# A change to a kernel

A Trainium2 kernel in Tile for eight cores. Each change is traced through the code before it is run; then its result is given, and at the end why.

## The inputs

From the reference program:

~~~python
kernel_name = 'mk_adaln_d1_jaxref_r8_c0a7a7'
~~~

The reference program's inputs, by name, type and shape, before any split over the cores:

~~~text
L0_attn_qkv: bfloat16 [4, 512, 256]
L0_attn_in_proj: bfloat16 [768, 256]
L0_attn_in_proj_bias: bfloat16 [768]
L0_attn_out_w: bfloat16 [256, 256]
L0_attn_out_b: bfloat16 [256]
L0_attn_alibi_slopes: bfloat16 [16]
L0_ffn_gate_w: bfloat16 [8, 256]
L0_ffn_w1: bfloat16 [704, 256]
L0_ffn_w3: bfloat16 [704, 256]
L0_ffn_w2: bfloat16 [256, 704]
L0_ffn_a1: bfloat16 [8, 16, 256]
L0_ffn_b1: bfloat16 [8, 704, 16]
L0_ffn_a3: bfloat16 [8, 16, 256]
L0_ffn_b3: bfloat16 [8, 704, 16]
L0_ffn_a2: bfloat16 [8, 16, 704]
L0_ffn_b2: bfloat16 [8, 256, 16]
L0_c: bfloat16 [4, 256]
L0_wmod: bfloat16 [256, 1536]
~~~

## The kernel

This version passes the check below.

~~~python
import ml_dtypes
import numpy as np
from concourse import bass, mybir
F = mybir.dt.float32
B = mybir.dt.bfloat16
U = mybir.dt.uint32
ALU = mybir.AluOpType
AF = mybir.ActivationFunctionType
NEG = -1.0e30
NEG2 = -1.0e18
SAFE = 1.0
AX = mybir.AxisListType
ET = mybir.EngineType
I = mybir.dt.int32
NWARM, NW2 = 7, 6
HINT_AT = 3
F1 = 4
W4, W5, W6 = 0, 15, 8
def input_shard_spec():
    return {
        "L0_attn_qkv": (("core_a", "core_b"), None, None),
        "L0_c": (("core_a", "core_b"), None),
    }
def _bf(a):
    return np.ascontiguousarray(a).astype(ml_dtypes.bfloat16)
def _tables():
    i = np.arange(128)
    kq = np.zeros((2, 36, 768), np.float32)
    aug = np.zeros((36, 2, 16, 32), np.float32)
    order = ((0, 1, 2, 3), (1, 0, 3, 2))
    for h in range(2):
        kq[h, 0, :] = 1.0
        for s in range(4):
            kq[h, 32, s * 128 : s * 128 + 128] = 128 * order[h][s]
            kq[h, 33, s * 128 : s * 128 + 128] = i
            if s % 2 == 0:
                q0 = 512 + s * 64
                kq[h, 32, q0 : q0 + 128] = 128 * order[h][s]
                kq[h, 33, q0 : q0 + 128] = i
        kq[h, 34, 512:640] = 1.0
        kq[h, 35, 512:768] = 1.0
        if h == 0:
            kq[h, 34, 128:256] = NEG2
            kq[h, 35, 384:512] = NEG2
    aug[32, 0, :, 18] = -1.0
    aug[33, 0, :, 19] = -1.0
    aug[32, 1, :, 16] = 1.0
    aug[33, 1, :, 17] = 1.0
    aug[34, :, :, 20] = 1.0
    aug[35, :, :, 21] = 1.0
    eidx = np.broadcast_to((np.arange(128) // 16).astype(np.float32)[None, :], (128, 128))
    ones_eo = np.zeros((128, 2, 32), np.float32)
    ones_eo[:, 0, :16] = 1.0
    ones_eo[:, 1, 16:] = 1.0
    sel = np.zeros((128, 2, 128), np.float32)
    hi = np.float32(_bf(np.float32(1e-10)))
    for p in range(2):
        sel[16 * p :: 32, p, :] = hi
        sel[16 * p + 1 :: 32, p, :] = np.float32(1e-10) - hi
    tab = np.concatenate([eidx, ones_eo.reshape(128, 64), sel.reshape(128, 256)], axis=1)
    return _bf(kq), _bf(aug.reshape(36, 1024)), _bf(tab)
def kernel(tc, ins, outs):
    with tc.sbuf_pool(name="sb", bufs=1) as sb, tc.sbuf_pool(name="wk", bufs=2) as wk, tc.psum_pool(
        name="ps", bufs=1
    ) as ps:
        with tc.manual_schedule():
            _body(tc, ins, outs, sb, wk, ps)
def _body(tc, ins, outs, sb, wk, ps):
    nc = tc.nc
    out = outs[0]
    x = ins["L0_attn_qkv"]
    in_proj = ins["L0_attn_in_proj"]
    pbias = ins["L0_attn_in_proj_bias"]
    out_w = ins["L0_attn_out_w"]
    out_b = ins["L0_attn_out_b"]
    slopes = ins["L0_attn_alibi_slopes"]
    gate_w = ins["L0_ffn_gate_w"]
    w1, w3, w2 = ins["L0_ffn_w1"], ins["L0_ffn_w3"], ins["L0_ffn_w2"]
    a1, b1 = ins["L0_ffn_a1"], ins["L0_ffn_b1"]
    a3, b3 = ins["L0_ffn_a3"], ins["L0_ffn_b3"]
    a2, b2 = ins["L0_ffn_a2"], ins["L0_ffn_b2"]
    cin, wmod = ins["L0_c"], ins["L0_wmod"]
    kq_np, aug_np, tab_np = _tables()
    kq_d = nc.inline_tensor(kq_np, name="kq_tab")
    aug_d = nc.inline_tensor(aug_np, name="aug_tab")
    tab_d = nc.inline_tensor(tab_np, name="misc_tab")
    PE, ACT, DVE, POOL = nc.tensor, nc.scalar, nc.vector, nc.gpsimd
    nm = [0]
    slow = {}
    fixed = {}
    def view(base, shape, dt):
        v = base[:] if len(base.shape) == 2 else base[:].rearrange("p a x -> p (a x)")
        if dt != F:
            v = v.bitcast(dt)
        n = int(np.prod(shape[1:]))
        v = v[0 : shape[0], 0:n]
        names = "abcd"[: len(shape) - 1]
        if len(names) == 1:
            return v
        return v.rearrange(
            f"p ({' '.join(names)}) -> p {' '.join(names)}", **{k: shape[1 + i] for i, k in enumerate(names[:-1])}
        )
    def b2t(shape, dt=F):
        if fixed:
            fixed["n2"] += 1
            return view(fixed["b2"][fixed["n2"] % len(fixed["b2"])], shape, dt)
        nm[0] += 1
        return ps.tile(shape, dt, name=f"pb{nm[0]}", tag="b2", bufs=3)
    def b1t(shape, dt=F):
        if fixed:
            fixed["n1"] += 1
            return view(fixed["b1"][fixed["n1"] % 2], shape, dt)
        nm[0] += 1
        return ps.tile(shape, dt, name=f"pa{nm[0]}", tag="b1", bufs=2)
    def T(shape, name, dt=B):
        return sb.tile(shape, dt, name=name)
    def mm(o, lhsT, rhs, start, stop):
        PE.matmul(o, lhsT=lhsT, rhs=rhs, start=start, stop=stop, skip_group_check=True)
    xt = T([128, 4, 256], "xt")
    kq = T([128, 768], "kq")
    augt = T([128, 2, 16, 32], "augt")
    ipn = T([128, 6, 256], "ipn")
    wvT = T([128, 2, 256], "wvT")
    wp = T([128, 2, 2, 16, 32], "wp")
    vp = T([128, 4, 8, 96], "vp")
    zero = T([128, 512], "zero")
    epsc = T([128, 1], "epsc", F)
    lim = T([128, 2], "lim", F)
    POOL.memset(lim[:, 0:1], 1.0e-19)
    POOL.memset(lim[:, 1:2], 10.0)
    ident = T([128, 128], "ident")
    identf = T([128, 128], "identf", F)
    caus = T([128, 128], "caus")
    DVE.memset(zero[:], 0.0)
    DVE.memset(epsc[:], 1e-5)
    DVE.memset(wp[:], 0.0)
    DVE.memset(vp[:], 0.0)
    hh = nc.sync.partition_id() % 2
    xv = x[0].rearrange("(a i) d -> a i d", i=128)
    for s, tix in enumerate((hh, 1 - hh, 2 + hh, 3 - hh)):
        nc.sync.dma_start(out=xt[:, s], in_=xv[bass.ds(tix, 1)][0])
    ACT.dma_start(out=ipn[:], in_=in_proj.rearrange("(b p) d -> p b d", p=128))
    c_col = T([128, 2], "c_col")
    ACT.dma_start(out=c_col[:], in_=cin[0].rearrange("(k p) -> p k", p=128))
    wm = T([128, 2, 1536], "wm")
    wmv = wmod.rearrange("(k p) n -> p k n", p=128)
    ACT.preload_act_table_set("natural_log_exp_and_others")
    ACT.dma_start(out=wm[:, :, 0:512], in_=wmv[:, :, 0:512])
    POOL.affine_select(
        out=ident[:], in_=zero[:, 0:128], compare_op=ALU.not_equal, fill=1.0, base=0,
        pattern=[[-1, 128]], channel_multiplier=1,
    )
    POOL.memset(augt[:], 0.0)
    POOL.memset(kq[:], 0.0)
    POOL.dma_start(out=augt[0:36].rearrange("p a b c -> p (a b c)"), in_=aug_d[:, :])
    prow = T([1, 768], "prow")
    srow = T([1, 16], "srow")
    orow = T([1, 256], "orow")
    POOL.dma_start(out=prow[:], in_=pbias[None, :])
    POOL.dma_start(out=srow[:], in_=slopes[None, :])
    vb = T([128, 256], "vb")
    POOL.dma_start(out=vb[:], in_=pbias[None, 512:768].to_broadcast([128, 256]))
    nc.sync.dma_start(out=kq[0:36, :], in_=kq_d[bass.ds(hh, 1)][0])
    POOL.affine_select(
        out=caus[:], in_=zero[:, 0:128], compare_op=ALU.is_ge, fill=NEG, base=0,
        pattern=[[1, 128]], channel_multiplier=-1,
    )
    tab = T([128, 448], "tab")
    nc.sync.dma_start(out=tab[:], in_=tab_d[:, :])
    nc.sync.dma_start(out=wm[:, :, 512:1536], in_=wmv[:, :, 512:1536])
    bn_ = {}
    for nme, bt in (("b1", b1), ("b3", b3)):
        bn_[nme] = T([64, 8, 11, 16], nme + "n")
        nc.sync.dma_start(out=bn_[nme][:], in_=bt.rearrange("e (p c) r -> p e c r", c=11))
    b2n = T([64, 8, 4, 16], "b2n")
    nc.sync.dma_start(out=b2n[:], in_=b2.rearrange("e (p c) r -> p e c r", c=4))
    gwn = T([8, 256], "gwn")
    nc.sync.dma_start(out=orow[:], in_=out_b[None, :])
    nc.sync.dma_start(out=gwn[:], in_=gate_w[:, :])
    owT = T([128, 2, 256], "owT")
    w1T = T([128, 2, 704], "w1T")
    w3T = T([128, 2, 704], "w3T")
    a1T = T([128, 2, 128], "a1T")
    a3T = T([128, 2, 128], "a3T")
    w2T = T([128, 6, 256], "w2T")
    a2T = T([128, 6, 128], "a2T")
    FS = [min(f * 128, 576) for f in range(6)]
    for c in range(2):
        nc.sync.dma_start(out=owT[:, c, :], in_=out_w[:, c * 128 : (c + 1) * 128], transpose=True)
    for c in range(2):
        nc.sync.dma_start(out=w1T[:, c, :], in_=w1[:, c * 128 : (c + 1) * 128], transpose=True)
        nc.sync.dma_start(out=w3T[:, c, :], in_=w3[:, c * 128 : (c + 1) * 128], transpose=True)
    for c in range(2):
        for a, aT in ((a1, a1T), (a3, a3T)):
            nc.sync.dma_start(
                out=aT[:, c, :], in_=a.rearrange("e r d -> (e r) d")[:, c * 128 : (c + 1) * 128], transpose=True
            )
    for f, f0 in enumerate(FS):
        nc.sync.dma_start(out=w2T[:, f, :], in_=w2[:, f0 : f0 + 128], transpose=True)
        nc.sync.dma_start(
            out=a2T[:, f, :], in_=a2.rearrange("e r f -> (e r) f")[:, f0 : f0 + 128], transpose=True
        )
    av_ = augt[0:1].rearrange("p s (par a) x -> p s par a x", par=2)
    for s, c0 in ((0, 16), (1, 18)):
        for k in range(2):
            POOL.tensor_scalar(
                av_[:, s, :, :, c0 + k], srow[:].rearrange("p (a par) -> p par a", par=2), 4.0, None, ALU.mult
            )
    for s in range(2):
        POOL.tensor_copy(
            av_[:, s, :, :, 0:16],
            prow[:, s * 256 : s * 256 + 256].rearrange("p (a par d) -> p par a d", par=2, d=16),
        )
    def warm(n, w=512):
        wu = view(fixed["b2"][1], [128, 512], F) if fixed else b2t([128, 512])
        for _ in range(n):
            mm(wu[:, 0:w], zero[:, 0:128], zero[:, 0:w], True, True)
    warm(NWARM)
    pw = b1t([128, 2, 512], B)
    for c in range(2):
        for b_ in range(4):
            PE.transpose(pw[:, c, b_ * 128 : b_ * 128 + 128], ipn[:, b_, c * 128 : c * 128 + 128], ident[:])
    pv = b1t([128, 2, 256], B)
    for c in range(2):
        for b_ in range(2):
            PE.transpose(pv[:, c, b_ * 128 : b_ * 128 + 128], ipn[:, 4 + b_, c * 128 : c * 128 + 128], ident[:])
    warm(NW2)
    en = T([128, 2], "en", F)
    rs = T([128, 2], "rs", F)
    sc = T([128, 2], "sc")
    scb = T([128, 2, 128], "scb")
    st = T([128, 4, 6], "st", F)
    mv = T([128, 4, 2], "mv", F)
    lnv = T([128, 4], "lnv", F)
    rstd = T([128, 4], "rstd", F)
    xn = T([128, 4, 256], "xn")
    modc = T([128, 8], "modc", F)
    def mod_cols(dst0, m0, bank=None):
        p = view(bank, [128, 4], F) if bank is not None else b1t([128, 4])
        for m in range(2):
            for c in range(2):
                for k in range(2):
                    o = (m0 + m) * 256 + c * 128
                    mm(p[:, m * 2 + c : m * 2 + c + 1], wm[:, k, o : o + 128], sc[:, k : k + 1], k == 0, k == 1)
        DVE.tensor_copy(modc[:, dst0 : dst0 + 2], p[:, 0:2])
        DVE.tensor_scalar(modc[:, dst0 + 2 : dst0 + 4], p[:, 2:4], 1.0, None, ALU.add)
    def stats(k):
        DVE.bn_stats(st[:, k, :], xt[:, k, :])
        DVE.bn_aggr(mv[:, k, :], st[:, k, :])
    def rstds(k0):
        ACT.activation(lnv[:, k0 : k0 + 2], mv[:, k0 : k0 + 2, 1], AF.Ln, bias=epsc[:])
        ACT.activation(rstd[:, k0 : k0 + 2], lnv[:, k0 : k0 + 2], AF.Exp, scale=-0.5)
    def xnorm(k):
        DVE.tensor_scalar(xn[:, k, :], xt[:, k, :], mv[:, k, 0:1], rstd[:, k : k + 1], ALU.subtract, ALU.mult)
    def wpcopy(eng, c, s_):
        eng(
            wp[:, c, s_].rearrange("p (par a) x -> p par a x", par=2)[:, :, :, 0:16],
            pw[:, c, s_ * 256 : s_ * 256 + 256].rearrange("p (a par d) -> p par a d", par=2, d=16),
        )
    ACT.activation(en[:], c_col[:], AF.Exp, scale=-1.0)
    for s_ in (1, 0):
        wpcopy(ACT.copy, 0, s_)
        wpcopy(ACT.copy, 1, s_)
    ACT.copy(wvT[:], pv[:])
    stats(0)
    stats(1)
    rstds(0)
    DVE.tensor_scalar(en[:], en[:], 1.0, None, ALU.add)
    stats(2)
    DVE.reciprocal(rs[:], en[:])
    stats(3)
    rstds(2)
    DVE.tensor_tensor(out=sc[:], in0=rs[:], in1=c_col[:], op=ALU.mult)
    xnorm(0)
    xnorm(1)
    mod_cols(0, 0)
    xnorm(2)
    xnorm(3)
    DVE.tensor_copy(scb[:], sc[:].unsqueeze(2).to_broadcast([128, 2, 128]))
    DVE.tensor_copy(identf[:], ident[:])
    kqT = T([128, 4, 768], "kqT")
    kT, qT = kqT[:, :, 0:512], kqT[:, :, 512:768]
    hT = T([128, 2, 512], "hT")
    hq = hT[:].rearrange("p c (t o i) -> p c t o i", t=2, o=2)
    GO = [0, 1, 2, 3]
    KQ = {}
    def kq_aug(g):
        KQ[g] = b2t([128, 2, 512])
        ws = slice(g * 4, g * 4 + 4)
        mm(KQ[g][:, 0], augt[:, 1, ws, :].rearrange("p a x -> p (a x)"), kq[:, 0:512], True, False)
        mm(KQ[g][:, 1, 0:256], augt[:, 0, ws, :].rearrange("p a x -> p (a x)"), kq[:, 512:768], True, False)
    def xpose(k):
        for c in range(2):
            PE.transpose(pT[c][:, k * 128 : (k + 1) * 128], xn[:, k, c * 128 : (c + 1) * 128], ident[:])
    pT = [b1t([128, 512], B) for _ in range(2)]
    xpose(0)
    xpose(1)
    kq_aug(0)
    kq_aug(2)
    xpose(2)
    xpose(3)
    kq_aug(1)
    DVE.tensor_scalar(hT[:, 0, :], pT[0][:], modc[:, 2:3], modc[:, 0:1], ALU.mult, ALU.add)
    ACT.activation(hT[:, 1, :], pT[1][:], AF.Identity, scale=modc[:, 3:4], bias=modc[:, 1:2])
    ZS = b1t([128, 2, 256])
    AV = b1t([128, 2, 256])
    def kqv(gi, g):
        ws = slice(g * 4, g * 4 + 4)
        p, p2 = KQ[g][:, 0], KQ[g][:, 1, 0:256]
        for c in range(2):
            mm(p, wp[:, c, 1, ws, :].rearrange("p a x -> p (a x)"), hT[:, c, :], False, c == 1)
        for c in range(2):
            mm(p2, wp[:, c, 0, ws, :].rearrange("p a x -> p (a x)"), hq[:, c, :, 0, :], False, c == 1)
        src = KQ[g][:].rearrange("p a x -> p (a x)")
        (ACT.copy if gi == 0 else DVE.tensor_copy)(kqT[:, g, :], src[:, 0:768])
    def vproj(t):
        p3 = view((ZS, AV)[t % 2], [128, 256], F)
        for c in range(2):
            mm(p3, hT[:, c, t * 128 : (t + 1) * 128], wvT[:, c, :], c == 0, c == 1)
        DVE.tensor_tensor(
            out=vp[:, t].rearrange("p a (two y) -> p a two y", y=48)[:, :, :, 0:16],
            in0=p3.rearrange("p (a two y) -> p a two y", two=2, y=16),
            in1=vb[:].rearrange("p (a two y) -> p a two y", two=2, y=16), op=ALU.add,
        )
    attT = [T([128, 2, 128], f"attT{t}") for t in range(2)]
    hold = {}
    uid = [0]
    zsb = T([128, 2, 256], "zsb")
    def score(dst, u, e, par, kb, qs, start):
        G, jj = u
        j = 2 * jj + e
        mm(
            dst, kT[32 * j : 32 * j + 32, par * 2 + G, kb * 128 : (kb + 1) * 128],
            qT[32 * j : 32 * j + 32, par * 2 + G, qs], start, False,
        )
    def score_a(u, par):
        if par == 0:
            uid[0] += 1
            EA = wk.tile([128, 2, 2, 2, 256], B, name=f"EA{uid[0]}", tag="EA", bufs=3)
            EC = wk.tile([128, 2, 2, 2, 128], B, name=f"EC{uid[0]}", tag="EC", bufs=3)
            hold[u] = [EA, EC]
        A = b2t([128, 2, 2, 256])
        for kb in range(2):
            for e in range(2):
                score(A[:, e, kb, :], u, e, par, kb, slice(0, 256), kb == 0)
        for e in range(2):
            mm(A[:, e, 0, 0:128], ident[:], caus[:], False, True)
        if slow:
            for e in range(2):
                i = (par * 2 + u[0]) * 4 + 2 * u[1] + e
                for kb in range(2):
                    for t in range(2):
                        mm(A[:, e, kb, t * 128 : t * 128 + 128], slow["ones"][:], slow["dg"][:, t, i, :], False, True)
        ACT.activation(hold[u][0][:, par], A[:], AF.Exp, scale=0.25)
    def score_c(u):
        C = b2t([128, 2, 2, 2, 128])
        for par in range(2):
            for kb in range(2):
                for e in range(2):
                    score(C[:, e, par, kb, :], u, e, par, 2 + kb, slice(128, 256), par == 0 and kb == 0)
        for e in range(2):
            mm(C[:, e, :, 0, :], ident[:], caus[:].unsqueeze(1).to_broadcast([128, 2, 128]), False, True)
        if slow:
            for e in range(2):
                for par in range(2):
                    i = (par * 2 + u[0]) * 4 + 2 * u[1] + e
                    for kb in range(2):
                        mm(C[:, e, par, kb, :], slow["ones"][:], slow["dg"][:, 1, i, :], False, True)
        return C
    def exp_c(u, C):
        ACT.activation(hold[u][1][:], C[:], AF.Exp, scale=0.25)
    def zsum(u):
        G, jj = u
        EA, EC = hold[u]
        for par in range(2):
            for kb in range(4):
                for e in range(2):
                    r = slice(64 * jj + 32 * e, 64 * jj + 32 * e + 32)
                    rhs = EA[:, par, e, kb, :] if kb < 2 else EC[:, e, par, kb - 2, :]
                    mm(
                        ZS[r, G, slice(0, 256) if kb < 2 else slice(128, 256)],
                        tab[:, 128 + 32 * par : 160 + 32 * par], rhs, G == 0 and par == 0 and kb == 0, False,
                    )
                    yield
    def zcopy(u):
        G, jj = u
        r = slice(64 * jj, 64 * jj + 64)
        ACT.activation(zsb[r, G, :], ZS[r, G, :], AF.Copy, accum_out=acc[r, G : G + 1])
    def zbc(u):
        G, jj = u
        uid[0] += 1
        p = b2t([128, 2, 2, 256])
        for par in range(2):
            for e in range(2):
                r = slice(64 * jj + 32 * e, 64 * jj + 32 * e + 32)
                mm(p[:, e, par, :], tab[r, 192 + 128 * par : 320 + 128 * par], zsb[r, G, :], par == 0, par == 1)
        EA, EC = hold[G, jj]
        XA = wk.tile([128, 2, 2, 2, 256], B, name=f"XA{uid[0]}", tag="XA")
        XC = wk.tile([128, 2, 2, 2, 128], B, name=f"XC{uid[0]}", tag="XC")
        late = u in U4[2:] and not slow
        cc = []
        for par in range(2):
            cp = wk.tile([128, 2, 256], B, name=f"cc{par}{uid[0]}", tag=f"cc{par}")
            cc.append(cp)
            on_act = u == U4[3] or (late and par == 1)
            (ACT.copy if on_act else DVE.tensor_copy)(cp[:], p[:, :, par, :])
        for par in range(2):
            DVE.tensor_tensor(
                out=XA[:, par], in0=EA[:, par], in1=cc[par][:].unsqueeze(2).to_broadcast([128, 2, 2, 256]), op=ALU.max
            )
            args = (
                XC[:, :, par], EC[:, :, par], cc[par][:, :, 128:256].unsqueeze(2).to_broadcast([128, 2, 2, 128])
            )
            if late and (u == U4[2] or par == 0):
                o_, a_, b_ = (v.bitcast(mybir.dt.int16) for v in args)
                POOL.tensor_tensor(out=o_, in0=a_, in1=b_, op=ALU.max)
            else:
                DVE.tensor_tensor(out=args[0], in0=args[1], in1=args[2], op=ALU.max)
        hold[G, jj] += [XA, XC, cc]
    def avs(u):
        G, jj = u
        EA, EC, XA, XC, cc = hold.pop((G, jj))
        for par in range(2):
            blk = slice(32 * par, 32 * par + 32)
            for kb in range(5):
                for e in range(2):
                    j = 2 * jj + e
                    r = slice(32 * j, 32 * j + 32)
                    if kb == 4:
                        mm(AV[r, G, 0:128], v23[:, G * 4 + j, blk], cc[par][:, e, 0:128], False, par == 1)
                        yield
                        continue
                    rx = XA[:, par, e, kb, :] if kb < 2 else XC[:, e, par, kb - 2, :]
                    mm(
                        AV[r, G, slice(0, 256) if kb < 2 else slice(128, 256)], vp[:, kb, G * 4 + j, blk], rx,
                        G == 0 and par == 0 and kb == 0, False,
                    )
                    yield
    acc = T([128, 3], "acc", F)
    rzs = {}
    def recip():
        uid[0] += 1
        lz = wk.tile([128, 2, 256], F, name=f"lz{uid[0]}", tag="lz")
        rz = wk.tile([128, 2, 256], F, name=f"rz{uid[0]}", tag="rz")
        ACT.activation(lz[:], ZS[:], AF.Ln)
        ACT.activation(rz[:], lz[:], AF.Exp, scale=-1.0)
        rzs["rz"] = rz
    def norm(t):
        z = slice(t * 128, t * 128 + 128)
        DVE.tensor_tensor(out=attT[t][:], in0=AV[:, :, z], in1=rzs["rz"][:, :, z], op=ALU.mult)
    def run(*gens):
        gens = list(gens)
        while gens:
            for g_ in list(gens):
                for _ in range(2):
                    if next(g_, 0) == 0:
                        gens.remove(g_)
                        break
    lowp = {}
    def low_layout(nme, fill):
        bT[nme] = T([128, 704], nme + "T")
        p = lowp[nme] = b2t([128, 11, 64], B)
        flat = p[:].rearrange("p c i -> p (c i)").bitcast(F)
        for _ in range(fill):
            mm(flat, zero[:, 0:128], zero[:, 0:352], True, True)
        for c in range(11):
            PE.transpose(p[:, c, :], bq[nme][:, c].rearrange("p e r -> p (e r)"), ident[0:64, 0:64])
    def low_evac(nme, copy):
        copy(bT[nme][:].rearrange("p (i c) -> p i c", c=11), lowp[nme][:].rearrange("p c i -> p i c"))
    U4 = [(0, 0), (1, 0), (0, 1), (1, 1)]
    DISP = {e_: 0 for e_ in (ET.PE, ET.Activation, ET.DVE)}
    kqv(0, 0)
    kqv(1, 2)
    vproj(0)
    score_a(U4[0], 0)
    score_a(U4[0], 1)
    kqv(2, 1)
    vproj(1)
    kq_aug(3)
    kqv(3, 3)
    Cn = score_c(U4[0])
    exp_c(U4[0], Cn)
    vproj(2)
    score_a(U4[1], 0)
    vproj(3)
    bT = {}
    bq = {}
    for nme in ("b1", "b3"):
        bq[nme] = T([64, 11, 8, 16], nme + "q")
        POOL.tensor_copy(bq[nme][:], bn_[nme][:].rearrange("p e c r -> p c e r"))
    b2q = T([64, 4, 8, 16], "b2q")
    POOL.tensor_copy(b2q[:], b2n[:].rearrange("p e c r -> p c e r"))
    v23 = T([128, 8, 96], "v23")
    POOL.tensor_tensor(out=v23[:], in0=vp[:, 2], in1=vp[:, 3], op=ALU.add)
    gg = T([128, 2, 256], "gg", F)
    gs = T([128, 2, 256], "gs", F)
    def gates():
        p = AV
        for n, m in ((0, 2), (1, 5)):
            for k in range(2):
                mm(p[:, n], scb[:, k, :], wm[:, k, m * 256 : m * 256 + 256], n == 0 and k == 0, n == 1 and k == 1)
        DVE.tensor_copy(gs[:], p[:])
    sg = T([128, 2, 256], "sg", F)
    raw = T([128, 2, 256], "raw", F)
    owg = T([128, 2, 256], "owg")
    org = T([1, 256], "org")
    def gates2():
        POOL.tensor_scalar(sg[:], gs[:], 0.0, 0.5, ALU.is_ge, ALU.subtract)
        POOL.tensor_tensor(out=raw[:], in0=gs[:], in1=sg[:], op=ALU.mult)
        POOL.tensor_scalar(raw[:], raw[:], 0.125, 4.0, ALU.max, ALU.mult)
        POOL.tensor_tensor(out=gg[:], in0=sg[:], in1=raw[:], op=ALU.mult)
        POOL.tensor_tensor(
            out=owg[:], in0=owT[:], in1=gg[:, 0:1, :].to_broadcast([128, 2, 256]), op=ALU.mult
        )
        POOL.tensor_tensor(out=org[:], in0=orow[:], in1=gg[0:1, 0, :], op=ALU.mult)
    for n, u in enumerate(U4):
        nxt = U4[n + 1] if n < 3 else None
        if nxt:
            score_a(nxt, 1)
        if n >= 2:
            run(avs(U4[n - 2]), zsum(u))
        else:
            run(zsum(u))
        if nxt:
            Cn = score_c(nxt)
        zcopy(u)
        if nxt:
            exp_c(nxt, Cn)
        if n == 0:
            gates()
            gates2()
        if n == 1:
            mod_cols(4, 3, AV)
        if n == HINT_AT:
            tc.switch_hint(DISP, 2, label="smx")
        zbc(u)
        if n < 2:
            score_a(U4[n + 2], 0)
        if n == 3:
            pxb = b2t([128, 2, 512])
            px = pxb[:, :, 0:256]
            for t in range(2):
                mm(px[:, t], ident[:], xt[:, 2 * t, :], True, False)
                mm(px[:, t], kq[0:1, 0:128], org[:], False, False)
            low_ = T([128, 512], "lowz")
            ACT.activation(low_[:], ZS[:].rearrange("p g q -> p (g q)"), AF.Exp, scale=-(2.0**61), accum_out=acc[:, 2:3])
            recip()
            low_layout("b1", F1)
            low_layout("b3", 0)
            low_evac("b1", ACT.copy)
            low_evac("b3", ACT.copy)
            run(avs(U4[2]))
            fl = pxb[0:1, 0, 256:257]
            for i in range(3):
                mm(fl, acc[:, i : i + 1], lim[:, i // 2 : i // 2 + 1], False, i == 2)
            safe = T([1, 1], "safe", I)
            DVE.tensor_scalar(safe[:], fl, SAFE, 0.0, ALU.is_le, ALU.is_equal)
            run(avs(U4[3]))
    b2r = T([128, 256], "b2r")
    gT = T([128, 2, 8], "gT", F)
    p = b2t([128, 272], B)
    for c in range(2):
        PE.transpose(p[:, 256 + 8 * c : 264 + 8 * c], gwn[:, c * 128 : (c + 1) * 128], ident[0:8, 0:8])
    for c in range(4):
        PE.transpose(p[:, c * 64 : c * 64 + 64], b2q[:, c].rearrange("p e r -> p (e r)"), ident[0:64, 0:64])
    ACT.copy(gT[:], p[:, 256:272].rearrange("p (c e) -> p c e", c=2))
    ACT.copy(
        b2r[:].rearrange("p (i c) -> p i c", c=4), p[:, 0:256].rearrange("p (c i) -> p i c", c=4)
    )
    POOL.memset(w2T[0:64, 5, :], 0.0)
    POOL.memset(a2T[0:64, 5, :], 0.0)
    w2g = T([128, 6, 256], "w2g")
    b2g = T([128, 256], "b2g")
    POOL.tensor_tensor(out=b2g[:], in0=b2r[:], in1=gg[:, 1, :], op=ALU.mult)
    POOL.tensor_tensor(
        out=w2g[:], in0=w2T[:], in1=gg[:, 1:2, :].to_broadcast([128, 6, 256]), op=ALU.mult
    )
    bad = nc.values_load(safe[:], engines=(ET.PE, ET.Activation, ET.DVE), min_val=0, max_val=1)
    x2 = T([128, 2, 256], "x2", F)
    st2 = T([128, 2, 6], "st2", F)
    mv2 = T([128, 2, 2], "mv2", F)
    lnv2 = T([128, 2], "lnv2", F)
    rstd2 = T([128, 2], "rstd2", F)
    xn2 = [T([128, 256], f"xn2{t}", F) for t in range(2)]
    h2f = [T([128, 2, 128], f"h2f{t}", F) for t in range(2)]
    h2T = [T([128, 2, 128], f"h2T{t}") for t in range(2)]
    mxs = T([128, 2, 16], "mxs", F)
    dg = T([128, 2, 16, 128], "dg")
    ones = T([128, 128], "ones")
    def attention_exact():
        DVE.memset(ones[:], 1.0)
        slow.update(ones=ones, dg=dg)
        fixed.update(b2=bufs2, n2=0)
        for g in range(4):
            for j in range(4):
                Sq = b2t([128, 2, 512])
                r = slice(32 * j, 32 * j + 32)
                for t in range(2):
                    nk = 256 * (t + 1)
                    mm(Sq[:, t, 0:nk], qT[r, g, t * 128 : t * 128 + 128], kT[r, g, 0:nk], True, False)
                for t in range(2):
                    mm(Sq[:, t, t * 256 : t * 256 + 128], caus[:], ident[:], False, True)
                for t in range(2):
                    i = g * 4 + j
                    DVE.tensor_reduce(
                        out=mxs[:, t, i : i + 1], in_=Sq[:, t, 0 : 256 * (t + 1)], axis=AX.X, op=ALU.max
                    )
                    DVE.tensor_scalar(dg[:, t, i, :], ident[:], mxs[:, t, i : i + 1], -1.0, ALU.mult, ALU.mult)
        for u in U4:
            score_a(u, 0)
            score_a(u, 1)
            Cn = score_c(u)
            exp_c(u, Cn)
            run(zsum(u))
            zcopy(u)
            zbc(u)
            run(avs(u))
        recip()
        slow.clear()
        for t in range(2):
            mm(px[:, t], ident[:], xt[:, 2 * t, :], True, False)
            mm(px[:, t], kq[0:1, 0:128], org[:], False, False)
    def project():
        norm(0)
        norm(1)
        for t in range(2):
            for G in range(2):
                mm(px[:, t], attT[t][:, G, :], owg[:, G, :], False, G == 1)
        warm(W5, 256)
        for t in range(2):
            DVE.bn_stats(st2[:, t, :], px[:, t])
            DVE.bn_aggr(mv2[:, t, :], st2[:, t, :])
            ACT.activation(lnv2[:, t : t + 1], mv2[:, t, 1:2], AF.Ln, bias=epsc[:])
            ACT.activation(rstd2[:, t : t + 1], lnv2[:, t : t + 1], AF.Exp, scale=-0.5)
        hp = [v[:, 0, :].rearrange("p (c i) -> p c i", c=2) for v in (ZS, AV)]
        for t in range(2):
            DVE.tensor_scalar(xn2[t][:], px[:, t], mv2[:, t, 0:1], rstd2[:, t : t + 1], ALU.subtract, ALU.mult)
            for c in range(2):
                PE.transpose(hp[t][:, c, :], xn2[t][:, c * 128 : (c + 1) * 128], identf[:])
        for t in range(2):
            for c in range(2):
                ACT.activation(
                    h2f[t][:, c, :], hp[t][:, c, :], AF.Identity, scale=modc[:, 6 + c : 7 + c], bias=modc[:, 4 + c : 5 + c]
                )
                DVE.tensor_scalar(
                    h2T[t][:, c, :], hp[t][:, c, :], modc[:, 6 + c : 7 + c], modc[:, 4 + c : 5 + c], ALU.mult, ALU.add
                )
        ACT.preload_act_table(AF.Silu)
        warm(W6, 256)
        ACT.copy(x2[:], px)
    lg = T([128, 2, 8], "lg", F)
    mx = T([128, 2, 8], "mx", F)
    ix = T([128, 2, 8], "ix", U)
    ixf = T([128, 2, 2], "ixf", F)
    oh = T([128, 2, 2, 128], "oh")
    MT = T([128, 2, 256], "MT")
    dd = T([128, 2], "dd", F)
    th = T([128, 2], "th", F)
    rw = T([128, 2, 2], "rw", F)
    zm = T([128, 2, 2, 256], "zm")
    act = T([128, 6, 512], "act")
    z2 = T([128, 2, 256], "z2")
    MD = T([128, 256], "MD")
    bufs2 = [b2t([128, 1024]) for _ in range(2)]
    ob = [T([128, 256], f"ob{t}") for t in range(2)]
    def ffn():
        X = [b2t([128, 2, 512]), None]
        XB = b2t([128, 2, 512])
        X[1] = b2t([128, 2, 512])
        CH = ((0, 1, 2, 3), (4, 5))
        sls = {}
        bank = b1t([128, 512])
        zp = b1t([128, 2, 256])
        pg = bank[:, 256:272].rearrange("p (t e) -> p t e", t=2)
        pm = bank[:, 0:256].bitcast(B).rearrange("p (s t i) -> p s t i", s=2, t=2)
        Y0 = bank.rearrange("p (t d) -> p t d", t=2)
        z2p = zp
        def tk(s_, t):
            return slice(s_ * 256 + t * 128, s_ * 256 + t * 128 + 128)
        def grp(t, g, n):
            return X[t][:, n, :] if g == 0 else XB[:, n, t * 256 : t * 256 + 256]
        def base(t, g, n):
            wt_ = (w1T, w3T)[n]
            for i, f in enumerate(CH[g]):
                for c in range(2):
                    mm(
                        grp(t, g, n)[:, i * 128 : i * 128 + 128], wt_[:, c, FS[f] : FS[f] + 128],
                        h2T[t][:, c, :], i == 0 and c == 0 and (g == 0 or t == 0), False,
                    )
        def fin(t, g, s_):
            k = len(CH[g])
            for n, nme in enumerate(("b1", "b3")):
                for i, f in enumerate(CH[g]):
                    mm(
                        grp(t, g, n)[:, i * 128 : i * 128 + 128], bT[nme][:, FS[f] : FS[f] + 128],
                        zm[:, n, s_, t * 128 : t * 128 + 128], False, True,
                    )
            sl = wk.tile([128, 512], B, name=f"sl{t}{g}{s_}", tag="sl", bufs=3)
            ACT.activation(sl[:, 0 : k * 128], grp(t, g, 0), AF.Silu)
            sls[t, g, s_] = sl
        def mul(t, g, s_):
            k = len(CH[g])
            DVE.tensor_tensor(
                out=act[:, CH[g][0] : CH[g][0] + k, tk(s_, t)],
                in0=grp(t, g, 1).rearrange("p (a i) -> p a i", a=k),
                in1=sls.pop((t, g, s_))[:, 0 : k * 128].rearrange("p (a i) -> p a i", a=k), op=ALU.mult,
            )
        def low(t, s_):
            z = slice(t * 128, t * 128 + 128)
            for f in range(6):
                mm(z2p[:, s_, z], a2T[:, f, :], act[:, f, tk(s_, t)], f == 0 and s_ == 0 and t == 0, f == 5)
            DVE.tensor_tensor(out=z2[:, s_, z], in0=z2p[:, s_, z], in1=MT[:, s_, z], op=ALU.mult)
        def yv(t, s_):
            return Y0[:, t, :] if s_ == 0 else X[0][:, t, 0:256]
        def down(t, s_):
            for f in range(6):
                mm(yv(t, s_), act[:, f, tk(s_, t)], w2g[:, f, :], f == 0 and (s_ == 1 or t == 0), False)
        prev = [x2[:, 0, :], x2[:, 1, :]]
        def close(t, s_):
            mm(yv(t, s_), z2[:, s_, t * 128 : t * 128 + 128], b2g[:], False, True)
        def mix(t, s_):
            dst = wk.tile([128, 256], F, name=f"t1{t}", tag="t1") if s_ == 0 else ob[t]
            DVE.scalar_tensor_tensor(
                out=dst[:], in0=yv(t, s_), scalar=rw[:, s_, t : t + 1], in1=prev[t], op0=ALU.mult, op1=ALU.add
            )
            prev[t] = dst[:]
        def top2(t):
            DVE.max(mx[:, t, :], pg[:, t, :])
            DVE.max_index(ix[:, t, :], mx[:, t, :], pg[:, t, :])
        def onehot(t):
            DVE.tensor_copy(ixf[:, t, :], ix[:, t, 0:2])
            for s_ in range(2):
                DVE.tensor_scalar(oh[:, s_, t, :], tab[:, 0:128], ixf[:, t, s_ : s_ + 1], 2.0, ALU.is_equal, ALU.mult)
        def flip(t):
            for s_ in range(2):
                PE.transpose(pm[:, s_, t, :], oh[:, s_, t, :], ident[:])
        def mask0(t):
            z = slice(t * 128, t * 128 + 128)
            DVE.tensor_copy(MT[:, :, z], pm[:, :, t, :])
            DVE.tensor_tensor(
                out=zm[:, :, 0, z], in0=zp[:, :, z], in1=MT[:, 0:1, z].to_broadcast([128, 2, 128]), op=ALU.mult
            )
        def mask1(t):
            z = slice(t * 128, t * 128 + 128)
            DVE.tensor_tensor(out=MD[:, z], in0=MT[:, 1, z], in1=MT[:, 0, z], op=ALU.subtract)
            DVE.tensor_tensor(
                out=zm[:, :, 1, z], in0=zp[:, :, z], in1=MD[:, z].unsqueeze(1).to_broadcast([128, 2, 128]), op=ALU.mult
            )
        def gate(t):
            for c in range(2):
                mm(pg[:, t, :], h2f[t][:, c, :], gT[:, c, :], c == 0, c == 1)
        gate(0)
        top2(0)
        onehot(0)
        base(0, 0, 0)
        base(0, 0, 1)
        for n, aT in enumerate((a1T, a3T)):
            for t in range(2):
                for c in range(2):
                    mm(zp[:, n, t * 128 : t * 128 + 128], aT[:, c, :], h2T[t][:, c, :], n + t + c == 0, c == 1)
        flip(0)
        mask0(0)
        gate(1)
        top2(1)
        base(0, 1, 0)
        base(0, 1, 1)
        fin(0, 0, 0)
        onehot(1)
        mask1(0)
        base(1, 1, 0)
        flip(1)
        base(1, 1, 1)
        fin(0, 1, 0)
        mask0(1)
        mul(0, 0, 0)
        DVE.tensor_tensor(out=dd[:], in0=mx[:, :, 1], in1=mx[:, :, 0], op=ALU.subtract)
        ACT.activation(th[:], dd[:], AF.Tanh, scale=0.5)
        mul(0, 1, 0)
        base(1, 0, 0)
        base(1, 0, 1)
        fin(0, 0, 1)
        mask1(1)
        fin(0, 1, 1)
        fin(1, 0, 0)
        DVE.tensor_scalar(rw[:, 1, :], th[:], 0.5, 0.5, ALU.mult, ALU.add)
        DVE.tensor_scalar(rw[:, 0, :], th[:], -0.5, 0.5, ALU.mult, ALU.add)
        mul(0, 0, 1)
        mul(0, 1, 1)
        low(0, 0)
        mul(1, 0, 0)
        down(0, 0)
        fin(1, 1, 0)
        low(0, 1)
        close(0, 0)
        mix(0, 0)
        down(0, 1)
        mul(1, 1, 0)
        close(0, 1)
        mix(0, 1)
        fin(1, 0, 1)
        fin(1, 1, 1)
        mul(1, 0, 1)
        low(1, 0)
        mul(1, 1, 1)
        down(1, 0)
        close(1, 0)
        low(1, 1)
        mix(1, 0)
        down(1, 1)
        close(1, 1)
        mix(1, 1)
    for arm in tc.Switch({ET.PE: bad, ET.Activation: bad, ET.DVE: bad}, 2, hint="smx"):
        if arm == 1:
            attention_exact()
        fixed.update(b2=[bufs2[0], bufs2[1], pxb], n2=2, b1=[ZS, AV], n1=1)
        project()
        ffn()
    fixed.clear()
    every = [T([128, 8, 256], f"every{t}") for t in range(2)]
    with tc.collective(replica_groups=[list(range(8))], shared_outs=[e_[:] for e_ in every], sems=2) as cc_:
        for t in range(2):
            cc_.remote_dma_broadcast_einops(every[t][:], ob[t][:], remote_sem=cc_.sems[t], repeat="R p f -> S p R f")
        ov = out.rearrange("b (a i) d -> i b a d", i=128)
        for t in range(2):
            cc_.wait_inc(cc_.sems[t], 16, acquire=[every[t][:]])
            for b in range(4):
                (nc.sync if b % 2 == 0 or t == 0 else nc.scalar).dma_start(
                    out=ov[:, b, t * 2 : t * 2 + 2, :], in_=every[t][:, 2 * b : 2 * b + 2, :]
                )
~~~

## The check

Each version is built for the chip and then run in the instruction-level simulator with its race detector on. The run must end, and the outputs must be finite and agree with the reference within bounds. A version can fail by a data race, a semaphore race, a deadlock, NaN or inf, wrong values, a read of memory that it has not written, or a refusal by the build. The simulator fills memory that was never written with NaN and refuses most reads of bytes that still belong to an earlier tile. Tile gives a tile its slot at its first write; tiles of one tag take their slots in the order in which the code first writes them, while other ready work may be reordered; a deadlock over slots is found when the kernel is built.

## Change 1, to the kernel above

~~~diff
--- before.py
+++ after.py
@@ -12,10 +12,10 @@
 AX = mybir.AxisListType
 ET = mybir.EngineType
 I = mybir.dt.int32
-NWARM, NW2 = 7, 6
+NWARM, NW2, WW = 28, 24, 128
 HINT_AT = 3
 F1 = 4
-W4, W5, W6 = 0, 15, 8
+W5, W6 = 9, 4
 def input_shard_spec():
     return {
         "L0_attn_qkv": (("core_a", "core_b"), None, None),
@@ -211,7 +211,7 @@
             av_[:, s, :, :, 0:16],
             prow[:, s * 256 : s * 256 + 256].rearrange("p (a par d) -> p par a d", par=2, d=16),
         )
-    def warm(n, w=512):
+    def warm(n, w=WW):
         wu = view(fixed["b2"][1], [128, 512], F) if fixed else b2t([128, 512])
         for _ in range(n):
             mm(wu[:, 0:w], zero[:, 0:128], zero[:, 0:w], True, True)
@@ -393,7 +393,7 @@
         for par in range(2):
             for e in range(2):
                 r = slice(64 * jj + 32 * e, 64 * jj + 32 * e + 32)
-                mm(p[:, e, par, :], tab[r, 192 + 128 * par : 320 + 128 * par], zsb[r, G, :], par == 0, par == 1)
+                mm(p[:, par, e, :], tab[r, 192 + 128 * par : 320 + 128 * par], zsb[r, G, :], e == 0, e == 1)
         EA, EC = hold[G, jj]
         XA = wk.tile([128, 2, 2, 2, 256], B, name=f"XA{uid[0]}", tag="XA")
         XC = wk.tile([128, 2, 2, 2, 128], B, name=f"XC{uid[0]}", tag="XC")
@@ -403,7 +403,7 @@
             cp = wk.tile([128, 2, 256], B, name=f"cc{par}{uid[0]}", tag=f"cc{par}")
             cc.append(cp)
             on_act = u == U4[3] or (late and par == 1)
-            (ACT.copy if on_act else DVE.tensor_copy)(cp[:], p[:, :, par, :])
+            (ACT.copy if on_act else DVE.tensor_copy)(cp[:], p[:, par])
         for par in range(2):
             DVE.tensor_tensor(
                 out=XA[:, par], in0=EA[:, par], in1=cc[par][:].unsqueeze(2).to_broadcast([128, 2, 2, 256]), op=ALU.max
@@ -637,14 +637,15 @@
             DVE.tensor_scalar(xn2[t][:], px[:, t], mv2[:, t, 0:1], rstd2[:, t : t + 1], ALU.subtract, ALU.mult)
             for c in range(2):
                 PE.transpose(hp[t][:, c, :], xn2[t][:, c * 128 : (c + 1) * 128], identf[:])
-        for t in range(2):
-            for c in range(2):
-                ACT.activation(
-                    h2f[t][:, c, :], hp[t][:, c, :], AF.Identity, scale=modc[:, 6 + c : 7 + c], bias=modc[:, 4 + c : 5 + c]
-                )
-                DVE.tensor_scalar(
-                    h2T[t][:, c, :], hp[t][:, c, :], modc[:, 6 + c : 7 + c], modc[:, 4 + c : 5 + c], ALU.mult, ALU.add
-                )
+        for c in range(2):
+            DVE.tensor_scalar(
+                h2f[0][:, c, :], hp[0][:, c, :], modc[:, 6 + c : 7 + c], modc[:, 4 + c : 5 + c], ALU.mult, ALU.add
+            )
+            ACT.activation(
+                h2f[1][:, c, :], hp[1][:, c, :], AF.Identity, scale=modc[:, 6 + c : 7 + c], bias=modc[:, 4 + c : 5 + c]
+            )
+        DVE.tensor_copy(h2T[0][:], h2f[0][:])
+        ACT.copy(h2T[1][:], h2f[1][:])
         ACT.preload_act_table(AF.Silu)
         warm(W6, 256)
         ACT.copy(x2[:], px)
~~~

### Trace

1. Hunks in diff order.
   - Constants: `NWARM, NW2, WW = 28, 24, 128`, `W5, W6 = 9, 4`, and `W4` is removed.
   - `warm`: the default width becomes `WW`. It writes a `b2` tile or `fixed["b2"][1]`.
   - `zbc` matmuls: the output goes from `p[:, e, par, :]` to `p[:, par, e, :]`, and the flags from `par == 0, par == 1` to `e == 0, e == 1`. This touches the two PSUM banks of `p`.
   - `zbc` copies: the source goes from `p[:, :, par, :]` to `p[:, par]`.
   - `project`: `h2f[0]` is now written by VectorE and `h2f[1]` by ScalarE. `h2T[0]` and `h2T[1]` become copies of them.

2. Constants. Does any line still read `W4`? The printed code names `W4` only in the removed assignment. `NWARM` and `NW2` go to `warm(NWARM)` and `warm(NW2)`, and `W5` and `W6` to `warm(W5, 256)` and `warm(W6, 256)`. No name is left dangling.

3. `warm`. `WW` is a module constant defined before `_body` runs, so the default resolves. `wu[:, 0:128]` is 512 bytes, inside the first bank of the tile. `zero[:, 0:128]` was filled by `DVE.memset(zero[:], 0.0)`. Every matmul has start and stop set and uses all 128 rows. The explicit 256 calls do not use the default. The number of `b2t` calls is unchanged, so the order of tag `b2` is unchanged. Nobody reads `wu`, and this hunk closes.

4. `zbc` geometry. `p = b2t([128, 2, 2, 256])` is fp32, so each partition has 2 × 2 × 256 × 4 = 4096 bytes, which is two banks. Index 1 picks the bank and index 2 picks bytes 0 or 1024 in it. Before, the bank was `e`; after, the bank is `par`.

5. `zbc` flags, taken as if the matmuls ran strictly one after another. Trip par=0, e=0 has start set, clears bank 0 on all four quadrants (M = 128) and writes columns 0–255. Trip par=0, e=1 has no start, finds the bits of columns 256–511 clear and overwrites. Trips par=1, e=0 and par=1, e=1 do the same in bank 1. In that order the values are right, and nothing sums wrongly.

6. Are the matmuls really one after another? The operands are `tab[r, ...]` and `zsb[r, G, :]` with `r = slice(64 * jj + 32 * e, 64 * jj + 32 * e + 32)`. For u = (0, 0): e=0 uses partitions 0–31 and e=1 uses 32–63. For the last u = (1, 1): e=0 uses 64–95 and e=1 uses 96–127. Each has K = 32, so each pair sits in two different row tiles of the array. The Trainium skill states in its TensorE page that matmuls in distinct row groups run concurrently, starting about 4 ns apart. With 256 moving columns each, a pair overlaps for nearly its whole length.

7. What does each pair write? Old first pair: (par 0, e 0) to bank 0 and (par 0, e 1) to bank 1. Third and fourth: bank 0 and bank 1 again. In the old order a bank only ever saw the row tile of its own `e`. New first pair: (0, 0) to bank 0 columns 0–255 and (0, 1) to bank 0 columns 256–511, on all 128 output partitions. Both concurrent writers hit one bank in every quadrant. The second pair does the same in bank 1.

8. Does any line order the pair? The two calls are adjacent in the `for e in range(2)` loop on one engine, with no consumer between them. Tile gives two TensorE instructions queue order only, and that does not cover different row tiles writing one bank. Disjoint columns do not help. The Trainium skill's PSUM page says that different row tiles may not access one bank at the same time, that software must synchronize them, and that two such writes into one bank × quadrant raise the collision error at four or more fp32 columns per matmul. Here there are 256 columns. In addition, the e=0 matmul is the one that clears the bank's bits, in the same bank where e=1 is writing.

9. Do other lines of the kernel do this already? In `score_a` the output is `A[:, e, kb, :]` with rows `32 * j`, j = 2·jj + e. Its bank is `e`, so each row tile has its own. In `score_c`, `C[:, e, par, kb, :]` takes 2 × 2 × 128 × 4 = 2048 bytes per `e`, again one bank per row tile. The full-height `ident` matmuls that follow overlap every row group, so they form no separate row tile. `zsum` and `avs` use all 128 rows of the stationary operand and differ only in output partitions, so they are column tiles. The `zbc` pair is therefore the new pattern.

10. `zbc` copies. `p[:, par]` is [128, 2, 256] over (e, q), and `cp` has that shape and order, so the consumers `cc[par][:]` and `cc[par][:, e, 0:128]` read the same meaning. For u = `U4[2]`, VectorE copies par 0 from bank 0 and ScalarE par 1 from bank 1, which separates the readers. Sound, but it does not concern the writers.

11. `project`. `hp[0]` views `ZS` and `hp[1]` views `AV`, one bank each. VectorE reads only `hp[0]` and ScalarE only `hp[1]`, so no bank has two readers. `tensor_scalar` with two [P, 1] fp32 scalars and `activation` with pointer scale and bias are forms already used on these operands. `h2f[t]` is written for c = 0 and 1 before `h2T[t]` copies it, and Tile tracks both tiles. The bf16 value is one rounding of the same fp32 affine result. `gate` and `base` still find both tiles fully written.

12. Weighing. The constants, `warm`, the copies and `project` all close. The `zbc` matmuls put two concurrently running row tiles in one PSUM bank for each `par`, four times on the ordinary path, with nothing ordering them. It is met on the first `zbc(U4[0])`, before any output exists. Serial values would be correct, so the forecast is a reported PSUM conflict rather than wrong numbers. What remains open is whether the detector checks row tiles within TensorE.

Verdict before the run: it fails with a data race (chance of passing: 14 in 100).

### Result

The version failed with a data race.

~~~text
concourse.bass_interp.WorkerRaceCondition: Worker process crashed during simulation: 1 (exit code 1), 2 (exit code 1), 3 (exit code 1), 4 (exit code 1), 5 (exit code 1), 6 (exit code 1), 7 (exit code 1), 8 (exit code 1)
Worker 1 raised bass_rust.PsumBankConflict: PSUM bank conflict (core 0): PE WRITE(pb20_482) and the earlier PE WRITE(pb20_482) both use PSUM bank 4, partitions 0-31, and nothing orders them: the earlier instruction is PE instruction #354 and engine PE is only synchronized with PE instructions through #324. PSUM collision: two Tensor Engine matmuls from different row tiles (stationary operands at SBUF partitions 0 and 32, tiling mode 32x128) write the same PSUM bank quadrant (partitions 0-127 and 0-127) without ordering. The PE array runs different row tiles of one tiling mode concurrently; on  [cut]
Prior Instruction I-483 :  PE Matmult wait:S[Activation_88]>=18 out=[dt.float32@pb20_482_set:[[1024, 128], [1, 256]]] in=[dt.bfloat16@zsb_343_set:[[512, 32], [1, 256]], dt.bfloat16@tab_153_set+192:[[448, 32], [1, 128]]] start_tensor_calc=True stop_tensor_calc=False tile_size=(32, 128) tile_position=(0, 0) ldweights=False  layer=timed_kernel
Current Instruction I-484 :  PE Matmult out=[dt.float32@pb20_482_set+256:[[1024, 128], [1, 256]]] in=[dt.bfloat16@zsb_343_set+16384:[[512, 32], [1, 256]], dt.bfloat16@tab_153_set+14528:[[448, 32], [1, 128]]] start_tensor_calc=False stop_tensor_calc=True tile_size=(32, 128) tile_position=(32, 0) ldweights=False  layer=timed_kernel
Prior Instruction Traceback:
File "kernel.py", line 67, in kernel
_body(tc, ins, outs, sb, wk, ps)
File "kernel.py", line 536, in _body
zbc(u)
File "kernel.py", line 396, in zbc
mm(p[:, par, e, :], tab[r, 192 + 128 * par : 320 + 128 * par], zsb[r, G, :], e == 0, e == 1)
File 
~~~

## Trying a fix

Steps 6 to 8 found it: I-483 and I-484 are the `e` pair of `zbc`, tile positions (0, 0) and (32, 0), unordered in PSUM bank 4. Left unordered, each row tile of the pair needs its own bank, so only the `zbc` layout, flags and matching copy source return to `e`.

~~~diff
--- before.py
+++ after.py
@@ -394,5 +394,5 @@
             for e in range(2):
                 r = slice(64 * jj + 32 * e, 64 * jj + 32 * e + 32)
-                mm(p[:, par, e, :], tab[r, 192 + 128 * par : 320 + 128 * par], zsb[r, G, :], e == 0, e == 1)
+                mm(p[:, e, par, :], tab[r, 192 + 128 * par : 320 + 128 * par], zsb[r, G, :], par == 0, par == 1)
         EA, EC = hold[G, jj]
         XA = wk.tile([128, 2, 2, 2, 256], B, name=f"XA{uid[0]}", tag="XA")
@@ -404,5 +404,5 @@
             cc.append(cp)
             on_act = u == U4[3] or (late and par == 1)
-            (ACT.copy if on_act else DVE.tensor_copy)(cp[:], p[:, par])
+            (ACT.copy if on_act else DVE.tensor_copy)(cp[:], p[:, :, par, :])
         for par in range(2):
             DVE.tensor_tensor(
~~~

With the bank picked by `e`, each bank of `p` sees one row tile, and `par == 0` clears it once before `par == 1` fills the other columns. The copies still deliver (e, q). No tile or slot count moves, and this layout passed before. The remaining risk is a fault in `project` that the early stop hid; its readers use separate banks and its copies follow complete writes, so passing is likely. Chance of passing: 93 in 100.

The patched version was refused by the build.

~~~text
(TensorTensor: I-648)Source Kernel "test_kernel:timed_kernel"File "kernel.py",line 416 [ERROR] [NCC_EBIR039] Integer operation max with dtype int16 not supported on Pool engine - This operation/dtype combination is not supported on Pool engine. Bitwise ops (and, or, xor, not) are only supported on DVE for 32-bit integers. abs_value_int is a unary op and not valid for TensorTensor.
~~~

### A second try, on top of the first

The run reports no PSUM conflict now; the build instead refuses I-648, which the first try left alone. Line 416 is `POOL.tensor_tensor(out=o_, in0=a_, in1=b_, op=ALU.max)` in `zbc`, on int16 views from line 415, and the message rejects integer max with int16 on Pool. Change 1 did not write that line; the output does not show why the refusal appears now. The branch runs where `late` holds: both `par` of `U4[2]` and `par == 0` of `U4[3]`. A repair must take the maximum in an accepted form. Pool on bf16 views might do, but no printed line shows that form. The `else` branch already does the bf16 maximum on VectorE with the same `args`, so all trips take it. No other printed line uses int16.

~~~diff
--- before.py
+++ after.py
@@ -412,9 +412,5 @@
                 XC[:, :, par], EC[:, :, par], cc[par][:, :, 128:256].unsqueeze(2).to_broadcast([128, 2, 2, 128])
             )
-            if late and (u == U4[2] or par == 0):
-                o_, a_, b_ = (v.bitcast(mybir.dt.int16) for v in args)
-                POOL.tensor_tensor(out=o_, in0=a_, in1=b_, op=ALU.max)
-            else:
-                DVE.tensor_tensor(out=args[0], in0=args[1], in1=args[2], op=ALU.max)
+            DVE.tensor_tensor(out=args[0], in0=args[1], in1=args[2], op=ALU.max)
         hold[G, jj] += [XA, XC, cc]
     def avs(u):
~~~

No int16 operation is left, and three maxima take a VectorE form already used for `U4[0]` and `U4[1]`. The operands are exponentials and positive floors, so bf16 and int16 order agree and values stay. `XC` keeps its shape, tag and write order, and `avs` has released its older slot before each late trip. What remains is another refusal behind this one, or a fault in `project`; both look less likely than a pass. Chance of passing: 84 in 100.

The patched version passed the check.

The second try began by saying that the run reported no PSUM conflict. What it had was only a refusal by the build, which says nothing about the race, so the evidence on the race is this pass. The pass confirms that the bank-by-`e` layout removes the conflict and that VectorE accepts the maxima; the patched version was not run on a chip. The patch cures the race. It gives up the per-`par` banks of `p`, so for `U4[2]` VectorE and ScalarE again read both banks, and it takes three maxima off Pool. The `project` hunk was not tested alone. No other printed line needs the same mend.

## Why change 1 failed

The Trainium skill's PSUM page decides the case: software must order writes of different row tiles into one bank × quadrant. TensorE queue order does not do so, and disjoint columns do not help. Before the change, `p[:, e, par, :]` gave each row tile of a `zbc` call its own bank.

The fault is one of the chip too: the skill records error 1004 at four or more fp32 columns per matmul, and here there are 256. This version on a chip is not run.

The build's refusal of the first try has a rule of its own, which the message states: an integer `max` with int16 is not supported on the Pool engine. That line stands unchanged in the kernel that passes above, and the runs do not explain the difference. The same maximum on the bf16 operands gives the same values, since exponentials and the positive floors order alike in both readings.

The trace in hindsight. The forecast before change 1 was right, and steps 6 to 8 decided it. The doubt left in step 12, whether the detector compares two TensorE writes by row tile, is settled: it does. The first conflict falls in `zbc`, as step 12 said. The values that step 5 worked out for strictly serial matmuls were not run.

The first try made the edit that cures the race, as the later pass shows, but it was refused over the int16 maximum on Pool, which its forecast did not name. The patched version passed once that maximum ran on VectorE.

To carry over. When a change swaps output indices of small-K matmuls, list for each PSUM bank which stationary start partitions write it: two row tiles of one tiling mode in one bank and quadrant need an ordering, however disjoint their columns.
